# DLRM tower: four table selections of the next pair brought forward, PSUM half-banks for them, and id loads split into five parts

A Trainium2 kernel in raw Bass, reviewed for correctness before it was run.

## The reference

~~~python
import numpy as np
import jax
import jax.numpy as jnp
def _softmax(x, axis=-1):
    return jax.nn.softmax(x, axis=axis)
def _gelu(x):
    return jax.nn.gelu(x, approximate=True)
def _silu(x):
    return jax.nn.silu(x)
def _sigmoid(x):
    return jax.nn.sigmoid(x)
def _layernorm(x, axis=-1, eps=1e-05):
    m = jnp.mean(x, axis=axis, keepdims=True)
    v = jnp.var(x, axis=axis, keepdims=True)
    return (x - m) / jnp.sqrt(v + eps)
def _scatter_add(tgt, idx, src, axis=0):
    return tgt.at[idx].add(src)
def _segment_sum(src, seg, n):
    return jax.ops.segment_sum(src, seg, n)
kernel_name = 'mk_dlrm_tower_d1_rec_r8_e66ad3'
def setup_inputs(seed: int=0):
    np.random.seed(seed)
    _w = jnp.asarray
    def _rec_inputs():
        import jax
        import jax.numpy as jnp
        _tk = jax.random.key(seed)
        ids = jnp.stack([jax.random.randint(jax.random.fold_in(_tk, 200 + f), (2048,), 0, v, jnp.int32) for f, v in enumerate([12500, 1250, 1250, 1250, 1000, 1000, 1250, 12500, 12500, 125000, 12500, 1000, 1250, 1000, 12500, 12500, 1000, 1250, 1000, 12500, 1000, 1250, 1000, 1000, 12500, 1250])], axis=1)
        tbl_0 = 0.05 * jax.random.normal(jax.random.fold_in(_tk, 500 + 0), (12500, 128), jnp.float32)
        tbl_1 = 0.05 * jax.random.normal(jax.random.fold_in(_tk, 500 + 1), (1250, 128), jnp.float32)
        tbl_2 = 0.05 * jax.random.normal(jax.random.fold_in(_tk, 500 + 2), (1250, 128), jnp.float32)
        tbl_3 = 0.05 * jax.random.normal(jax.random.fold_in(_tk, 500 + 3), (1250, 128), jnp.float32)
        tbl_4 = 0.05 * jax.random.normal(jax.random.fold_in(_tk, 500 + 4), (1000, 128), jnp.float32)
        tbl_5 = 0.05 * jax.random.normal(jax.random.fold_in(_tk, 500 + 5), (1000, 128), jnp.float32)
        tbl_6 = 0.05 * jax.random.normal(jax.random.fold_in(_tk, 500 + 6), (1250, 128), jnp.float32)
        tbl_7 = 0.05 * jax.random.normal(jax.random.fold_in(_tk, 500 + 7), (12500, 128), jnp.float32)
        tbl_8 = 0.05 * jax.random.normal(jax.random.fold_in(_tk, 500 + 8), (12500, 128), jnp.float32)
        tbl_9 = 0.05 * jax.random.normal(jax.random.fold_in(_tk, 500 + 9), (125000, 128), jnp.float32)
        tbl_10 = 0.05 * jax.random.normal(jax.random.fold_in(_tk, 500 + 10), (12500, 128), jnp.float32)
        tbl_11 = 0.05 * jax.random.normal(jax.random.fold_in(_tk, 500 + 11), (1000, 128), jnp.float32)
        tbl_12 = 0.05 * jax.random.normal(jax.random.fold_in(_tk, 500 + 12), (1250, 128), jnp.float32)
        tbl_13 = 0.05 * jax.random.normal(jax.random.fold_in(_tk, 500 + 13), (1000, 128), jnp.float32)
        tbl_14 = 0.05 * jax.random.normal(jax.random.fold_in(_tk, 500 + 14), (12500, 128), jnp.float32)
        tbl_15 = 0.05 * jax.random.normal(jax.random.fold_in(_tk, 500 + 15), (12500, 128), jnp.float32)
        tbl_16 = 0.05 * jax.random.normal(jax.random.fold_in(_tk, 500 + 16), (1000, 128), jnp.float32)
        tbl_17 = 0.05 * jax.random.normal(jax.random.fold_in(_tk, 500 + 17), (1250, 128), jnp.float32)
        tbl_18 = 0.05 * jax.random.normal(jax.random.fold_in(_tk, 500 + 18), (1000, 128), jnp.float32)
        tbl_19 = 0.05 * jax.random.normal(jax.random.fold_in(_tk, 500 + 19), (12500, 128), jnp.float32)
        tbl_20 = 0.05 * jax.random.normal(jax.random.fold_in(_tk, 500 + 20), (1000, 128), jnp.float32)
        tbl_21 = 0.05 * jax.random.normal(jax.random.fold_in(_tk, 500 + 21), (1250, 128), jnp.float32)
        tbl_22 = 0.05 * jax.random.normal(jax.random.fold_in(_tk, 500 + 22), (1000, 128), jnp.float32)
        tbl_23 = 0.05 * jax.random.normal(jax.random.fold_in(_tk, 500 + 23), (1000, 128), jnp.float32)
        tbl_24 = 0.05 * jax.random.normal(jax.random.fold_in(_tk, 500 + 24), (12500, 128), jnp.float32)
        tbl_25 = 0.05 * jax.random.normal(jax.random.fold_in(_tk, 500 + 25), (1250, 128), jnp.float32)
        _rk = jax.random.fold_in(_tk, 7)
        r_dense_features = -0.000520686 + 1.00062 * jax.random.normal(jax.random.fold_in(_rk, 101), (2048, 128), jnp.float32)
        W_top1 = 0.0405887 * jax.random.normal(jax.random.fold_in(_tk, 801), (607, 512), jnp.float32)
        W_top2 = 0.0441942 * jax.random.normal(jax.random.fold_in(_tk, 802), (512, 256), jnp.float32)
        W_top3 = 0.0625 * jax.random.normal(jax.random.fold_in(_tk, 803), (256, 1), jnp.float32)
        b_top1 = jnp.zeros((512,), jnp.float32)
        b_top2 = jnp.zeros((256,), jnp.float32)
        return (r_dense_features, ids, tbl_0, tbl_1, tbl_2, tbl_3, tbl_4, tbl_5, tbl_6, tbl_7, tbl_8, tbl_9, tbl_10, tbl_11, tbl_12, tbl_13, tbl_14, tbl_15, tbl_16, tbl_17, tbl_18, tbl_19, tbl_20, tbl_21, tbl_22, tbl_23, tbl_24, tbl_25, W_top1, b_top1, W_top2, b_top2, W_top3)
    r_dense_features, ids, tbl_0, tbl_1, tbl_2, tbl_3, tbl_4, tbl_5, tbl_6, tbl_7, tbl_8, tbl_9, tbl_10, tbl_11, tbl_12, tbl_13, tbl_14, tbl_15, tbl_16, tbl_17, tbl_18, tbl_19, tbl_20, tbl_21, tbl_22, tbl_23, tbl_24, tbl_25, W_top1, b_top1, W_top2, b_top2, W_top3 = _rec_inputs()
    def _L0_rec_setup():
        import jax, jax.numpy as jnp
        import numpy as np
        F = 26
        B, D = (2048, 128)
        _IU0, _IU1 = np.triu_indices(F + 1, k=1)
        _IU0 = jnp.asarray(_IU0)
        _IU1 = jnp.asarray(_IU1)
        key = jax.random.key(seed)
        k1, k2 = jax.random.split(key)
        dense_features = jax.random.normal(k1, (B, D), dtype=jnp.float32)
        sparse_features = jax.random.normal(k2, (B, F, D), dtype=jnp.float32)
        return {'dense_features': dense_features, 'sparse_features': sparse_features}
    _L0_rec_all = _L0_rec_setup()
    _L0_rec_in = {k: v for k, v in _L0_rec_all.items() if k in ()}
    del _L0_rec_all
    return {'r_dense_features': r_dense_features, 'ids': ids, 'tbl_0': tbl_0, 'tbl_1': tbl_1, 'tbl_2': tbl_2, 'tbl_3': tbl_3, 'tbl_4': tbl_4, 'tbl_5': tbl_5, 'tbl_6': tbl_6, 'tbl_7': tbl_7, 'tbl_8': tbl_8, 'tbl_9': tbl_9, 'tbl_10': tbl_10, 'tbl_11': tbl_11, 'tbl_12': tbl_12, 'tbl_13': tbl_13, 'tbl_14': tbl_14, 'tbl_15': tbl_15, 'tbl_16': tbl_16, 'tbl_17': tbl_17, 'tbl_18': tbl_18, 'tbl_19': tbl_19, 'tbl_20': tbl_20, 'tbl_21': tbl_21, 'tbl_22': tbl_22, 'tbl_23': tbl_23, 'tbl_24': tbl_24, 'tbl_25': tbl_25, 'W_top1': W_top1, 'b_top1': b_top1, 'W_top2': W_top2, 'b_top2': b_top2, 'W_top3': W_top3}
def reference(r_dense_features, ids, tbl_0, tbl_1, tbl_2, tbl_3, tbl_4, tbl_5, tbl_6, tbl_7, tbl_8, tbl_9, tbl_10, tbl_11, tbl_12, tbl_13, tbl_14, tbl_15, tbl_16, tbl_17, tbl_18, tbl_19, tbl_20, tbl_21, tbl_22, tbl_23, tbl_24, tbl_25, W_top1, b_top1, W_top2, b_top2, W_top3):
    import jax
    import jax.numpy as jnp
    def _L0_rec_ref(dense_features, sparse_features):
        import jax, jax.numpy as jnp
        import numpy as np
        F = 26
        B, D = (2048, 128)
        _IU0, _IU1 = np.triu_indices(F + 1, k=1)
        _IU0 = jnp.asarray(_IU0)
        _IU1 = jnp.asarray(_IU1)
        combined = jnp.concatenate([dense_features[:, None, :], sparse_features], axis=1)
        interactions = jnp.einsum('bfd,bgd->bfg', combined, combined)
        interactions_flat = interactions[:, _IU0, _IU1]
        return jnp.concatenate([dense_features, interactions_flat], axis=1)
    e = jnp.stack([tbl_0[ids[:, 0]], tbl_1[ids[:, 1]], tbl_2[ids[:, 2]], tbl_3[ids[:, 3]], tbl_4[ids[:, 4]], tbl_5[ids[:, 5]], tbl_6[ids[:, 6]], tbl_7[ids[:, 7]], tbl_8[ids[:, 8]], tbl_9[ids[:, 9]], tbl_10[ids[:, 10]], tbl_11[ids[:, 11]], tbl_12[ids[:, 12]], tbl_13[ids[:, 13]], tbl_14[ids[:, 14]], tbl_15[ids[:, 15]], tbl_16[ids[:, 16]], tbl_17[ids[:, 17]], tbl_18[ids[:, 18]], tbl_19[ids[:, 19]], tbl_20[ids[:, 20]], tbl_21[ids[:, 21]], tbl_22[ids[:, 22]], tbl_23[ids[:, 23]], tbl_24[ids[:, 24]], tbl_25[ids[:, 25]]], axis=1)
    z = _L0_rec_ref(r_dense_features, e)
    z = z.reshape(z.shape[0], -1)
    h = jnp.concatenate([z, r_dense_features], axis=1)
    h = jnp.maximum(h @ W_top1 + b_top1, 0.0)
    h = jnp.maximum(h @ W_top2 + b_top2, 0.0)
    y = h @ W_top3
    return y
_drawn_inputs = setup_inputs
def setup_inputs(seed=0):
    import zlib
    import numpy as np
    out = dict(_drawn_inputs(seed))
    spreads = {'b_top1': (0.0, 0.1), 'b_top2': (0.0, 0.1)}
    factors = {}
    for name, (base, spread) in spreads.items():
        noise = np.random.default_rng([zlib.crc32(name.encode()), seed]).standard_normal(out[name].shape)
        drawn = base * np.exp(spread * noise) if base else spread * noise
        out[name] = jnp.asarray(drawn.astype(out[name].dtype))
    for name, factor in factors.items():
        out[name] = (out[name] * factor).astype(out[name].dtype)
    return out
~~~

## The kernel before

This version passed the check below.

~~~python
from contextlib import ExitStack
import concourse.bass as bass
from concourse import mybir
F32 = mybir.dt.float32
I32 = mybir.dt.int32
U32 = mybir.dt.uint32
F32R = mybir.dt.float32r
ALU = mybir.AluOpType
ACT = mybir.ActivationFunctionType
B, D, F = 2048, 128, 26
C = F + 1
T = 128
PAIR = 2 * T
NP = B // PAIR
N1, N2 = 512, 256
QUAD = 4
GS = T // 4
COLS = 2
EACH = 4 // COLS
WIDE = 128 // COLS
BLK = EACH * C
BLKC = EACH * F
GB = 8
NG = GS // GB
NH = NG // 2
RISE = WIDE * (COLS - 1) + BLK
HALF = C // 2
RPC = 9
KP = RPC * HALF
NCH = C * HALF // KP
M1, M2 = N1 // 128, N2 // 128
SEL = 9
VS = 1000
VC = -(-VS // 128)
VP = VS // VC
SPRAY = VP // 16 * 16
RAW = 6
ORDER = list(range(RAW, SEL)) + list(range(RAW))
RING = 3
EARLY = 2
FIRST = 3
PARTS = (0, 2, 5, SEL)
NGATHER = F - SEL
QUADS = [range(k, min(k + QUAD, NGATHER)) for k in range(0, NGATHER, QUAD)]
NQ = len(QUADS)
HIGH = -(1 << 12)
def feature_order(sizes):
    last = [n for n in range(F) if sizes[n] == VS][-SEL:]
    return [n for n in range(F) if n not in last] + last
def pair_rows():
    rows = [C * p + k for p in range(C - 1) for k in range(HALF)]
    return rows + list(range(HALF, 2 * HALF))
def selections(q, first, second):
    if first:
        starts = [0] + [FIRST + p * (SEL - FIRST) // (NQ - 1) for p in range(NQ)]
        return range(starts[q], starts[q + 1])
    n, early = NQ, EARLY if second else 1
    if not second:
        q, n = q - 1, n - 1
        if q < 0:
            return range(0)
    return range(early + q * (SEL - early) // n, early + (q + 1) * (SEL - early) // n)
def program(nc, x_t, ids, ids_t, tables, w_dense, w_pairs, b1, w2, b2, w3, out):
    ctx = ExitStack()
    with ctx:
        def sb(name, shape, dt=F32):
            return ctx.enter_context(nc.sbuf_tensor(name, shape, dt))
        def ps(name):
            return ctx.enter_context(nc.psum_tensor(name, [128, 512], F32))
        def sem(name):
            return ctx.enter_context(nc.semaphore(name))
        square = nc.dram_tensor("square", (C * F, PAIR), F32, kind="Internal").ap()
        ident = sb("ident", [128, 128])
        index = sb("index", [T, 2 * NP * F], I32)
        rows = [sb(f"rows{a}", [T, NGATHER, D]) for a in range(2)]
        feats = [sb(f"feats{a}", [D, GS, 4, C]) for a in range(2)]
        both_prods = sb("prods", [128, 2 * BLKC * GS])
        prods = [both_prods[:, a * BLKC * GS:(a + 1) * BLKC * GS].rearrange("p (c g) -> p c g", c=BLKC)
                 for a in range(2)]
        pairs_h2 = sb("pairs_h2", [128, (NCH + M2) * PAIR])
        pairs = pairs_h2[0:KP, 0:NCH * PAIR].rearrange("p (c s) -> p c s", c=NCH)
        h2 = pairs_h2[:, NCH * PAIR:].rearrange("p (m s) -> p m s", m=M2)
        weights = sb("weights", [128, (NCH + 1) * N1 + M1 * N2])
        wpairs = weights[0:KP, 0:NCH * N1].rearrange("p (c n) -> p c n", c=NCH)
        wdense = weights[:, NCH * N1:(NCH + 1) * N1]
        w2s = weights[:, (NCH + 1) * N1:].rearrange("p (k n) -> p k n", k=M1)
        ids_all = [sb(f"ids_all{b}", [128, SEL, PAIR], I32) for b in range(2)]
        row_of = sb("row_of", [128, VC], I32)
        onehot = [sb(f"onehot{k}", [128, VC, PAIR], F32R) for k in range(RING)]
        high = [sb(f"high{k}", [128, VC, D], F32R) for k in range(SEL)]
        low = [sb(f"low{k}", [128, VC, D], F32R) for k in range(SEL)]
        dense = sb("dense", [D, B])
        h1 = sb("h1", [128, M1, PAIR])
        masked = h1.rearrange("p m s -> p (m s)").rearrange("p (c d) -> p c d", c=VC)
        wagain = pairs_h2[:, NCH * PAIR:]
        w3s = sb("w3s", [128, M2])
        b1s = sb("b1s", [128, M1])
        b2s = sb("b2s", [128, M2])
        y = sb("y", [T, B // T])
        spare = sb("spare", [128, VC * D])
        homes = [both_prods[:, k * VC * D:(k + 1) * VC * D] for k in range(3)]
        homes += [pairs_h2[:, 0:VC * D], weights[:, 0:VC * D], weights[:, VC * D:2 * VC * D],
                  weights[:, 2 * VC * D:], dense[:, B - VC * D:], spare[:, :]]
        piece = [homes[ORDER.index(k)].rearrange("p (c d) -> p c d", c=VC) for k in range(SEL)]
        p_turn = [ps(f"p_turn{k}") for k in range(2)]
        p_pair = ctx.enter_context(nc.psum_tensor("p_gram", [128, 2, 512], F32))
        p_gram = [p_pair[:, k, :] for k in range(2)]
        p_sel = [ps(f"p_sel{k}") for k in range(2)]
        p_mlp = ps("p_mlp")
        p_rows = ps("p_rows")
        def bank1(m, tail):
            return (p_turn + p_sel)[m] if tail else p_mlp
        def bank2(m, tail):
            return p_gram[m] if tail else p_mlp
        s_zero = sem("s_zero")
        s_ident = sem("s_ident")
        s_row_of = sem("s_row_of")
        s_rows_kept = sem("s_rows_kept")
        s_first_dense = sem("s_first_dense")
        s_dense = sem("s_dense")
        s_weights = sem("s_weights")
        s_late = sem("s_late")
        s_wdense = sem("s_wdense")
        s_table = [sem(f"s_table{k}") for k in range(SEL)]
        s_masked = sem("s_masked")
        s_high = sem("s_high")
        s_low = sem("s_low")
        s_index = sem("s_index")
        s_rows = [[sem(f"s_rows{a}_{q}") for q in range(NQ)] for a in range(2)]
        s_turned = sem("s_turned")
        s_feats = sem("s_feats")
        s_fdense = sem("s_fdense")
        s_ids_all = [sem(f"s_ids_all{b}") for b in range(2)]
        s_first_ids = [sem(f"s_first_ids{n}") for n in range(len(PARTS) - 2)] + [s_ids_all[0]]
        s_onehot = sem("s_onehot")
        s_sel = sem("s_sel")
        s_fsel = sem("s_fsel")
        s_gram = sem("s_gram")
        s_prods = sem("s_prods")
        s_stored = [sem(f"s_stored{a}") for a in range(2)]
        s_pairs = sem("s_pairs")
        s_last = [sem(f"s_last{c}") for c in range(NCH)]
        s_h1 = sem("s_h1")
        s_h1r = sem("s_h1r")
        s_h2 = sem("s_h2")
        s_h2r = sem("s_h2r")
        s_y = sem("s_y")
        s_yr = sem("s_yr")
        s_out = sem("s_out")
        s_passed = sem("s_passed")
        def store_quarter(queue, a, js):
            for j in js:
                dst = square.rearrange("(f g) s -> f g s", g=F)
                lo = a * T + j * GS
                at, part = WIDE * (j // EACH) + C * (j % EACH), F * (j % EACH)
                queue.dma_start(dst[:, :, lo:lo + GS], prods[a][at:at + C, part:part + F, :]).then_inc(s_stored[a], 16)
        def load_chunks(queue, tiles, chunks):
            at, n = tiles[0] * T, len(tiles) * T
            for c in chunks:
                done = s_last[min(c, NCH - 1)] if tiles == (1,) else s_pairs
                k = min(RPC, C - 1 - c * RPC)
                if c < NCH:
                    src = bass.AP(square.tensor, C * RPC * c * PAIR + at,
                                  [[C * PAIR, k], [PAIR, HALF], [1, n]])
                    queue.dma_start(pairs[0:k * HALF, c, at:at + n], src).then_inc(done, 16)
                else:
                    src = bass.AP(square.tensor, HALF * PAIR + at, [[PAIR, HALF], [1, n]])
                    queue.dma_start(pairs[KP - HALF:KP, NCH - 1, at:at + n], src).then_inc(done, 16)
        block = ctx.enter_context(nc.Block())
        @block.sync
        def _(sp):
            def load_ids_all(i, b):
                src = ids_t[bass.ds(i, 1), :].to_broadcast([128, SEL * PAIR])
                sp.dma_start(ids_all[b].rearrange("p k s -> p (k s)"), src).then_inc(s_ids_all[b], 16)
            def load_first_ids(n):
                ks = slice(PARTS[n], PARTS[n + 1])
                src = ids_t[0:1, ks.start * PAIR:ks.stop * PAIR].to_broadcast([128, (ks.stop - ks.start) * PAIR])
                sp.dma_start(ids_all[0][:, ks, :].rearrange("p k s -> p (k s)"), src)\
                  .then_inc(s_first_ids[n], 16)
            def load_weights():
                sp.wait_ge(s_low, ORDER.index(2) + 1)
                sp.sem_inc(s_passed, 1)
                sp.dma_start(wdense[:, :], w_dense[0, :, :]).then_inc(s_weights, 16)
                sp.dma_start(wagain, w_dense[1, :, :]).then_inc(s_weights, 16)
                sp.dma_start(wpairs[:, :, :], w_pairs.rearrange("c p n -> p c n")).then_inc(s_weights, 16)
                sp.dma_start(w3s[:, :], w3).then_inc(s_weights, 16)
                sp.dma_start(b1s[:, :], b1).then_inc(s_weights, 16)
                sp.dma_start(b2s[:, :], b2).then_inc(s_weights, 16)
            def load_late():
                sp.wait_ge(s_low, SEL)
                sp.sem_inc(s_passed, 1)
                sp.dma_start(w2s[:, :, :], w2.rearrange("(k p) n -> p k n", p=128)).then_inc(s_late, 16)
                sp.dma_start(dense[:, B - VC * D:], x_t[:, B - VC * D:]).then_inc(s_late, 16)
            sp.dma_start(index[:, :], ids).then_inc(s_index, 16)
            load_first_ids(0)
            for k in range(SEL):
                t = tables[F - 1 - k].rearrange("(p c) d -> p c d", c=VC)
                raw = piece[k]
                for p in (slice(0, SPRAY), slice(SPRAY, VP)):
                    sp.dma_start(raw[p, :, :], t[p, :, :]).then_inc(s_table[k], 16)
                if k < 2:
                    load_first_ids(k + 1)
                if k == 1:
                    sp.dma_start(dense[:, 0:PAIR], x_t[:, 0:PAIR]).then_inc(s_first_dense, 16)
            load_ids_all(1, 1)
            sp.dma_start(dense[:, PAIR:B - VC * D], x_t[:, PAIR:B - VC * D]).then_inc(s_dense, 16)
            def store(i, a, first=False, js=range(4)):
                sp.wait_ge(s_prods, (2 * i + a + 1) * NG)
                sp.sem_inc(s_passed, 1)
                if a == 0 and not first:
                    sp.wait_ge(s_pairs, 64 * i)
                store_quarter(sp, a, js)
            def read_back(i, tiles, first=False, chunks=range(NCH + 1)):
                for a in tiles:
                    sp.wait_ge(s_stored[a], 64 * i + 64)
                    sp.sem_inc(s_passed, 1)
                if not first:
                    sp.wait_ge(s_h1, M1 * i)
                load_chunks(sp, tiles, chunks)
            def pair(i, b, first=False, second=False, last=False, late=False):
                if not first:
                    store(i - 1, 1, first=second)
                    read_back(i - 1, (0, 1), first=second)
                if second:
                    load_late()
                store(i, 0, first=first)
                if not (last or late):
                    sp.wait_ge(s_onehot, SEL * (i + 1))
                    sp.sem_inc(s_passed, 1)
                    load_ids_all(i + 2, b)
                if first:
                    load_weights()
                if last:
                    read_back(i, (0,))
            pair(0, 0, first=True)
            pair(1, 1, second=True)
            with sp.Fori(1, NP // 2 - 1) as h:
                for b in range(2):
                    pair(2 * h + b, b)
            pair(NP - 2, 0, late=True)
            pair(NP - 1, 1, last=True)
            store(NP - 1, 1, js=(0, 1))
            read_back(NP - 1, (1,), chunks=(0, 1))
            sp.wait_ge(s_yr, NP + 1)
            sp.dma_start(out, y[:, :]).then_inc(s_out, 16)
            sp.wait_ge(s_out, 16)
        @block.gpsimd
        def _(pool):
            def pair(i, first=False):
                for a in range(2):
                    for q, quad in enumerate(QUADS):
                        if not first:
                            pool.wait_ge(s_turned, NQ * (2 * i - 2 + a) + q + 1)
                            pool.sem_inc(s_passed, 1)
                        for f in quad:
                            pool.indirect_dma_start(
                                out=rows[a][:, f, :], out_offset=None, in_=tables[f],
                                in_offset=bass.IndirectOffsetOnAxis(
                                    ap=index[:, (2 * i + a) * F + f:(2 * i + a) * F + f + 1].bitcast(U32), axis=0),
                            ).then_inc(s_rows[a][q], 16)
            pool.iota(row_of[:, :], pattern=[[1, VC]], base=0, channel_multiplier=VC).then_inc(s_row_of, 1)
            pool.wait_ge(s_zero, 1)
            pool.affine_select(out=ident[:, :], in_=ident[:, :], compare_op=ALU.not_equal, fill=1.0,
                               base=0, pattern=[[-1, 128]], channel_multiplier=1).then_inc(s_ident, 1)
            pool.wait_ge(s_index, 16)
            pair(0, first=True)
            for i in range(1, NP):
                pair(i)
        @block.tensor
        def _(pe):
            def turn(i, a, q, first=False):
                n = NQ * (2 * i + a) + q
                quad = QUADS[q]
                pe.wait_ge(s_rows[a][q], 16 * len(quad) * (i + 1))
                if not (first and a == 0 and q < 2):
                    pe.wait_ge(s_feats, n - 1)
                for k, f in enumerate(quad):
                    mm = pe.transpose(p_turn[(NQ * a + q) % 2][:, k * T:k * T + T], rows[a][:, f, :],
                                      ident[:, :])
                mm.then_inc(s_turned, 1)
            def select_raw(k):
                pe.wait_ge(s_table[k], 32)
                pe.wait_ge(s_onehot, k + 1)
                if k >= 2:
                    pe.wait_ge(s_fsel, k - 1)
                for c in range(VC):
                    mm = pe.matmul(p_sel[k % 2][:, 0:PAIR], piece[k][0:VP, c, :],
                                   onehot[k % RING][0:VP, c, :].bitcast(F32),
                                   start=(c == 0), stop=(c == VC - 1))
                mm.then_inc(s_sel, 1)
            def select(i, k, first=False, second=False):
                n = SEL * i + k
                if first and k < RAW:
                    select_raw(k)
                    return
                pe.wait_ge(s_onehot, n + 1)
                if first or second:
                    pe.wait_ge(s_high, ORDER.index(k) + 1)
                    pe.wait_ge(s_low, ORDER.index(k) + 1)
                if not (first and k < 2):
                    pe.wait_ge(s_fsel, n - 1 if SEL % 2 == 0 or k > 0 else n)
                for c in range(VC):
                    hot = onehot[k % RING][0:VP, c, :]
                    for part in (high, low):
                        mm = pe.matmul(p_sel[k % 2][:, 0:PAIR], part[k][0:VP, c, :], hot,
                                       start=(c == 0 and part is high),
                                       stop=(c == VC - 1 and part is low))
                mm.then_inc(s_sel, 1)
            def gram(i, a, banks):
                t = 2 * i + a
                if 0 in banks:
                    pe.wait_ge(s_feats, NQ * (t + 1))
                    pe.wait_ge(s_fsel, SEL * (i + 1))
                    pe.wait_ge(s_fdense, t + 1)
                for b in banks:
                    n = NG * t + b
                    if not (isinstance(n, int) and n < 2):
                        pe.wait_ge(s_prods, n - 1)
                    for k in range(GB):
                        for tile in range(COLS):
                            js = slice(EACH * tile, EACH * tile + EACH)
                            group = feats[a][:, GB * b + k, js, :].rearrange("d j f -> d (j f)")
                            mm = pe.matmul(p_gram[b % 2][WIDE * tile:WIDE * tile + BLK, BLKC * k:BLKC * k + BLKC], group,
                                           feats[a][:, GB * b + k, js, 1:C], start=True, stop=True)
                    mm.then_inc(s_gram, 1)
            def layer1(i, m, first=False):
                if m >= 1:
                    pe.wait_ge(s_h1r, M1 * i + m)
                elif not first:
                    pe.wait_ge(s_yr, i)
                cols = slice(128 * m, 128 * m + 128)
                pe.matmul(bank1(m, False)[:, 0:PAIR], wdense[:, cols], dense[:, bass.ds(i * PAIR, PAIR)],
                          start=True, stop=False)
                if m == 0:
                    pe.wait_ge(s_pairs, 64 * (i + 1))
                for c in range(NCH):
                    mm = pe.matmul(bank1(m, False)[:, 0:PAIR], wpairs[:, c, cols], pairs[:, c, :],
                                   start=False, stop=(c == NCH - 1))
                mm.then_inc(s_h1, 1)
            def layer1_dense(tile):
                for m in range(M1):
                    pe.matmul(bank1(m, True)[:, 0:T], wdense[:, 128 * m:128 * m + 128],
                              dense[:, tile * T:tile * T + T], start=True, stop=False)
            def layer1_pairs(own, last=False):
                for c in range(NCH):
                    if last:
                        pe.wait_ge(s_last[c], 32 if c == NCH - 1 else 16)
                    elif c == 0:
                        pe.wait_ge(s_pairs, 64 * NP)
                    for m in range(M1):
                        mm = pe.matmul(bank1(m, True)[:, 0:T], wpairs[:, c, 128 * m:128 * m + 128],
                                       pairs[:, c, own], start=False, stop=(c == NCH - 1))
                        if c == NCH - 1:
                            mm.then_inc(s_h1, 1)
            def layer2(u, own, blocks=range(M2), tail=False):
                if not tail:
                    pe.wait_ge(s_h1r, M1 * (u + 1))
                for m in blocks:
                    if not tail and m >= 1:
                        pe.wait_ge(s_h2r, M2 * u + m)
                    for k in range(M1):
                        if tail and m == 0:
                            pe.wait_ge(s_h1r, M1 * u + k + 1)
                        mm = pe.matmul(bank2(m, tail)[:, 0:own.stop - own.start],
                                       w2s[:, k, 128 * m:128 * m + 128], h1[:, k, own],
                                       start=(k == 0), stop=(k == M1 - 1))
                    mm.then_inc(s_h2, 1)
            def layer3(u, own):
                for a in range(own.start // T, own.stop // T):
                    for k in range(M2):
                        if a == own.start // T and (k == 0 or own.stop - own.start == T):
                            pe.wait_ge(s_h2r, M2 * u + (k + 1 if own.stop - own.start == T else M2))
                        mm = pe.matmul(p_mlp[:, a:a + 1], h2[:, k, a * T:a * T + T], w3s[:, k:k + 1],
                                       start=(k == 0), stop=(k == M2 - 1))
                mm.then_inc(s_y, 1)
            both = slice(0, PAIR)
            def pair(i, first=False, second=False, last=False):
                if second:
                    gram(0, 1, range(NG))
                for q in range(NQ):
                    if first:
                        for k in selections(q, first, second):
                            select(i, k, first, second)
                    turn(i, 0, q, first)
                    if q < 2 and not (first or second):
                        gram(i - 1, 1, range(NH * q, NH * q + (NH + 1) // 2))
                        if q == 0:
                            select(i, 0)
                        gram(i - 1, 1, range(NH * q + (NH + 1) // 2, NH * q + NH))
                    for k in selections(q, first, second) if not first else ():
                        select(i, k, first, second)
                if second:
                    pe.wait_ge(s_weights, 96)
                    pe.wait_ge(s_wdense, 1)
                    pe.wait_ge(s_dense, 16)
                for q in range(NQ):
                    turn(i, 1, q, first)
                    if q < 2:
                        for m in range(2 * q, 2 * q + 2):
                            if not first:
                                layer1(i - 1, m, first=second)
                            gram(i, 0, range(NH * m // 2, NH * (m + 1) // 2))
                    if first and q < EARLY:
                        select(1, q, second=True)
                    if q == 2 and second:
                        pe.wait_ge(s_late, 32)
                    if q in (2, 3) and not first:
                        layer2(i - 1, both, (q - 2,))
                    if q == NQ - 1 and not (first or last):
                        layer3(i - 1, both)
            pe.wait_ge(s_ident, 1)
            pair(0, first=True)
            pair(1, second=True)
            with pe.Fori(2, NP - 1) as i:
                pair(i)
            pair(NP - 1, last=True)
            gram(NP - 1, 1, range(NG))
            layer1_dense(2 * (NP - 1))
            layer3(NP - 2, both)
            layer1_pairs(slice(0, T))
            pe.wait_ge(s_prods, 2 * NP * NG)
            layer2(NP - 1, slice(0, T), tail=True)
            layer1_dense(2 * NP - 1)
            pe.wait_ge(s_yr, NP - 1)
            layer3(NP - 1, slice(0, T))
            layer1_pairs(slice(T, PAIR), last=True)
            layer2(NP, slice(T, PAIR), tail=True)
            pe.wait_ge(s_yr, NP)
            layer3(NP, slice(T, PAIR))
        @block.scalar
        def _(act):
            def keep(i, a, q, first=False):
                quad = QUADS[q]
                act.wait_ge(s_turned, NQ * (2 * i + a) + q + 1)
                dst = feats[a][:, :, :, 1 + quad[0]:1 + quad[-1] + 1].rearrange("d g j f -> d f j g")
                src = p_turn[(NQ * a + q) % 2][:, 0:len(quad) * T].rearrange("d (f j g) -> d f j g", j=4, g=GS)
                nc.scalar.activation(dst, src, ACT.Copy).then_inc(s_feats, 1)
            def high_bits(k):
                act.wait_ge(s_masked, ORDER.index(k) + 1)
                nc.scalar.activation(high[k][0:VP, :, :], masked[0:VP, :, :], ACT.Copy).then_inc(s_high, 1)
            def keep_dense(i, a):
                src = dense[:, bass.ds((2 * i + a) * T, T)].rearrange("d (j g) -> d j g", j=4)
                nc.scalar.activation(feats[a][:, :, :, 0].rearrange("d g j -> d j g"), src,
                                     ACT.Copy).then_inc(s_fdense, 1)
            def keep_selected(i, k, first=False):
                f = C - 1 - k
                if k == 0 and not first:
                    act.wait_ge(s_gram, NG * 2 * i)
                act.wait_ge(s_sel, SEL * i + k + 1)
                for a in range(2):
                    src = p_sel[k % 2][:, a * T:a * T + T].rearrange("d (j g) -> d j g", j=4)
                    ins = nc.scalar.activation(feats[a][:, :, :, f].rearrange("d g j -> d j g"), src, ACT.Copy)
                ins.then_inc(s_fsel, 1)
            def keep_prods(i, a, banks, first=False):
                t = 2 * i + a
                if first:
                    act.wait_ge(s_low, 3)
                if banks[0] == 0 and not first:
                    act.wait_ge(s_stored[a], 64 * i)
                for b in banks:
                    act.wait_ge(s_gram, NG * t + b + 1)
                    src = p_gram[b % 2][0:RISE, 0:GB * BLKC].rearrange("p (g c) -> p c g", g=GB)
                    nc.scalar.activation(prods[a][0:RISE, :, GB * b:GB * b + GB], src, ACT.Copy)\
                      .then_inc(s_prods, 1)
            def pair(i, first=False, second=False):
                if not first:
                    act.wait_ge(s_gram, NG * (2 * i - 1))
                keep_dense(i, 0)
                if second:
                    keep_prods(0, 1, range(NG), first=True)
                    high_bits(4)
                for q in range(NQ):
                    if first:
                        for k in selections(q, first, second):
                            if RAW <= k + 2 < SEL:
                                high_bits(k + 2)
                            keep_selected(i, k, first)
                    keep(i, 0, q, first)
                    if not (first or second) and q < 2:
                        keep_prods(i - 1, 1, range(NH * q, NH * q + NH))
                    if second and q == 0:
                        for k in range(EARLY):
                            keep_selected(i, k)
                        high_bits(5)
                    if q == 1 and not (first or second):
                        keep_selected(i, 0)
                    for k in selections(q, first, second) if not first else ():
                        keep_selected(i, k, first)
                keep_dense(i, 1)
                for q in range(NQ):
                    if first and q != 3:
                        high_bits(min(q, 3))
                    keep(i, 1, q, first)
                    if q < 2:
                        keep_prods(i, 0, range(NH * q, NH * q + NH), first=first)
            act.wait_ge(s_first_dense, 16)
            pair(0, first=True)
            act.wait_ge(s_dense, 16)
            pair(1, second=True)
            act.wait_ge(s_late, 32)
            with act.Fori(2, NP) as i:
                pair(i)
            keep_prods(NP - 1, 1, range(NG))
            act.wait_ge(s_prods, 2 * NP * NG)
            store_quarter(act, 1, (2, 3))
            act.wait_ge(s_stored[1], 64 * NP)
            load_chunks(act, (1,), (2, 3))
        @block.vector
        def _(dve):
            def split_high(k):
                dve.wait_ge(s_table[k], 32)
                if k != ORDER[0]:
                    dve.wait_ge(s_low, ORDER.index(k))
                raw = piece[k]
                nc.vector.tensor_scalar(masked[0:VP, :, :].bitcast(I32), raw[0:VP, :, :].bitcast(I32),
                                        HIGH, None, ALU.bitwise_and).then_inc(s_masked, 1)
            def split_low(k):
                dve.wait_ge(s_masked, ORDER.index(k) + 1)
                dve.wait_ge(s_high, ORDER.index(k) + 1)
                if k < RAW:
                    dve.wait_ge(s_sel, k + 1)
                raw = piece[k]
                nc.vector.tensor_tensor(low[k][0:VP, :, :], raw[0:VP, :, :], masked[0:VP, :, :],
                                        ALU.subtract).then_inc(s_low, 1)
            def make_onehot(i, b, k, first=False):
                if first and k in PARTS:
                    dve.wait_ge(s_first_ids[PARTS.index(k)], 16)
                elif k == 0:
                    dve.wait_ge(s_ids_all[b], 16 * (i // 2 + 1) if isinstance(i, int) else 8 * (i - b) + 16)
                if k >= RING:
                    dve.wait_ge(s_sel, SEL * i + k - RING + 1)
                elif k == 0 and not first:
                    dve.wait_ge(s_sel, SEL * i)
                at = ids_all[b][:, k, :]
                at = bass.AP(at.tensor, at.offset, [list(at.ap[0]), [0, VC], [1, PAIR]])
                of = p_rows[:, 0:VC].bitcast(I32)
                of = bass.AP(of.tensor, of.offset, [list(of.ap[0]), [1, VC], [0, PAIR]])
                nc.vector.tensor_tensor(onehot[k % RING][:, :, :], at, of, ALU.is_equal).then_inc(s_onehot, 1)
            def relu1(u, own, m, tail=False):
                dve.wait_ge(s_h1, M1 * u + m + 1)
                nc.vector.tensor_scalar(h1[:, m, own], bank1(m, tail)[:, 0:own.stop - own.start],
                                        b1s[:, m:m + 1], 0.0, ALU.add, ALU.max).then_inc(s_h1r, 1)
            def relu2(u, own, m, tail=False):
                dve.wait_ge(s_h2, M2 * u + m + 1)
                nc.vector.tensor_scalar(h2[:, m, own], bank2(m, tail)[:, 0:own.stop - own.start],
                                        b2s[:, m:m + 1], 0.0, ALU.add, ALU.max).then_inc(s_h2r, 1)
            def result(u, tile, own):
                own = slice(own.start // T, own.stop // T)
                dve.wait_ge(s_y, u + 1)
                nc.vector.tensor_copy(y[:, bass.ds(tile, own.stop - own.start)], p_mlp[:, own])\
                         .then_inc(s_yr, 1)
            nc.vector.memset(ident[:, :], 0.0).then_inc(s_zero, 1)
            nc.vector.memset(p_pair[32:64, :, :], 0.0)
            dve.wait_ge(s_row_of, 1)
            nc.vector.tensor_copy(p_rows[:, 0:VC].bitcast(I32), row_of[:, :]).then_inc(s_rows_kept, 1)
            dve.wait_ge(s_rows_kept, 1)
            for k in range(RAW):
                make_onehot(0, 0, k, first=True)
            for k in range(RAW, SEL):
                split_high(k)
                make_onehot(0, 0, k, first=True)
                split_low(k)
            def pair(i, b, second=False, last=False):
                own = slice(0, PAIR)
                for k in range(RING, SEL):
                    if second and k < RAW:
                        split_high(k)
                    make_onehot(i, b, k)
                    if second and k < RAW:
                        split_low(k)
                if second:
                    dve.wait_ge(s_weights, 96)
                    nc.vector.tensor_tensor(wdense[:, :], wdense[:, :], wagain, ALU.add)\
                             .then_inc(s_wdense, 1)
                for m in range(M1):
                    relu1(i - 1, own, m)
                    if m % 2 == 1 and not last:
                        make_onehot(i + 1, 1 - b, m // 2)
                for m in range(M2):
                    relu2(i - 1, own, m)
                result(i - 1, 2 * (i - 1), own)
                if not last:
                    for k in range(M1 // 2, RING):
                        make_onehot(i + 1, 1 - b, k)
            for k in range(RING):
                split_high(k)
                make_onehot(1, 1, k)
                split_low(k)
            pair(1, 1, second=True)
            with dve.Fori(1, NP // 2 - 1) as h:
                for b in range(2):
                    pair(2 * h + b, b)
            pair(NP - 2, 0)
            pair(NP - 1, 1, last=True)
            for a in range(2):
                own = slice(a * T, a * T + T)
                for m in range(M1):
                    relu1(NP - 1 + a, own, m, tail=True)
                for m in range(M2):
                    relu2(NP - 1 + a, own, m, tail=True)
                result(NP - 1 + a, 2 * (NP - 1) + a, own)
def kernel(**inputs):
    import numpy as np
    import concourse.bacc as bacc
    from concourse.bass_utils import run_bass_kernel_spmd
    w1 = np.asarray(inputs["W_top1"])
    order = feature_order([inputs[f"tbl_{n}"].shape[0] for n in range(F)])
    place = [0] + [1 + n for n in order]
    f, g = np.triu_indices(C, k=1)
    row_of = {(int(p), int(q)): D + n for n, (p, q) in enumerate(zip(f, g))}
    rows = [row_of[tuple(sorted((place[r // F], place[r % F + 1])))] for r in pair_rows()]
    ids = np.asarray(inputs["ids"])[:, order]
    arrays = {
        "in_x_t": np.ascontiguousarray(np.asarray(inputs["r_dense_features"]).T),
        "in_ids": np.ascontiguousarray(ids.reshape(2 * NP, T, F).transpose(1, 0, 2).reshape(T, 2 * NP * F)),
        "in_ids_t": np.ascontiguousarray(ids.T[:F - 1 - SEL:-1].reshape(SEL, NP, PAIR).transpose(1, 0, 2)
                                         .reshape(NP, SEL * PAIR)),
        "in_w_dense": np.ascontiguousarray(np.stack([w1[0:D], w1[D + len(f):]])),
        "in_w_pairs": np.ascontiguousarray(w1[rows].reshape(NCH, KP, N1)),
        "in_b1": np.ascontiguousarray(np.asarray(inputs["b_top1"]).reshape(M1, 128).T),
        "in_w2": np.ascontiguousarray(inputs["W_top2"]),
        "in_b2": np.ascontiguousarray(np.asarray(inputs["b_top2"]).reshape(M2, 128).T),
        "in_w3": np.ascontiguousarray(np.asarray(inputs["W_top3"]).reshape(M2, 128).T),
    }
    for n in range(F):
        arrays[f"in_table_{n}"] = np.ascontiguousarray(inputs[f"tbl_{order[n]}"])
    nc = bacc.Bacc("TRN2", target_bir_lowering=False, num_devices=1)
    ap = {k: nc.dram_tensor(k, a.shape, mybir.dt.from_np(a.dtype), kind="ExternalInput").ap()
          for k, a in arrays.items()}
    out = nc.dram_tensor("out_y", (T, B // T), F32, kind="ExternalOutput").ap()
    program(nc, ap["in_x_t"], ap["in_ids"], ap["in_ids_t"], [ap[f"in_table_{n}"] for n in range(F)],
            ap["in_w_dense"], ap["in_w_pairs"], ap["in_b1"], ap["in_w2"], ap["in_b2"], ap["in_w3"],
            out)
    r = run_bass_kernel_spmd(nc, [arrays], core_ids=[0])
    return np.ascontiguousarray(r.results[0]["out_y"].T).reshape(B, 1)
~~~

## The change

The change issues the first four one-hot selections of pair i+1 during the second half of pair i, so that the tensor engine has work while layers 1 and 2 wait for the vector engine. Their results are held two to a PSUM bank, in halves chosen by `place`, until the scalar engine copies them out in the next pair. The ids of pair i+2 now arrive in five parts. Each part is loaded once its slots of `ids_all` have been read, so that the one-hot masks can be built earlier.

~~~diff
--- before.py
+++ after.py
@@ -36,9 +36,10 @@
 SPRAY = VP // 16 * 16
 RAW = 6
 ORDER = list(range(RAW, SEL)) + list(range(RAW))
 RING = 3
-EARLY = 2
+IDS_PARTS = -(-SEL // 2)
+HELD = 4
 FIRST = 3
 PARTS = (0, 2, 5, SEL)
 NGATHER = F - SEL
 QUADS = [range(k, min(k + QUAD, NGATHER)) for k in range(0, NGATHER, QUAD)]
@@ -53,14 +54,15 @@
 def selections(q, first, second):
     if first:
         starts = [0] + [FIRST + p * (SEL - FIRST) // (NQ - 1) for p in range(NQ)]
         return range(starts[q], starts[q + 1])
-    n, early = NQ, EARLY if second else 1
-    if not second:
-        q, n = q - 1, n - 1
-        if q < 0:
-            return range(0)
-    return range(early + q * (SEL - early) // n, early + (q + 1) * (SEL - early) // n)
+    start = 1 if second else 2
+    q, n = q - start, NQ - start
+    if q < 0:
+        return range(0)
+    return range(HELD + q * (SEL - HELD) // n, HELD + (q + 1) * (SEL - HELD) // n)
+def place(k, first):
+    return (k // 2, k % 2) if k < HELD and not first else (k % 2, 0)
 def program(nc, x_t, ids, ids_t, tables, w_dense, w_pairs, b1, w2, b2, w3, out):
     ctx = ExitStack()
     with ctx:
         def sb(name, shape, dt=F32):
@@ -176,8 +178,15 @@
                 ks = slice(PARTS[n], PARTS[n + 1])
                 src = ids_t[0:1, ks.start * PAIR:ks.stop * PAIR].to_broadcast([128, (ks.stop - ks.start) * PAIR])
                 sp.dma_start(ids_all[0][:, ks, :].rearrange("p k s -> p (k s)"), src)\
                   .then_inc(s_first_ids[n], 16)
+            def load_ids_part(i, b, p):
+                ks = slice(2 * p, min(2 * p + 2, SEL))
+                seen = (4, 6, 8, 9, 10)[p]
+                sp.wait_ge(s_onehot, SEL * (i - 2) + seen)
+                sp.sem_inc(s_passed, 1)
+                src = ids_t[bass.ds(i, 1), ks.start * PAIR:ks.stop * PAIR].to_broadcast([128, (ks.stop - ks.start) * PAIR])
+                sp.dma_start(ids_all[b][:, ks, :].rearrange("p k s -> p (k s)"), src).then_inc(s_ids_all[b], 16)
             def load_weights():
                 sp.wait_ge(s_low, ORDER.index(2) + 1)
                 sp.sem_inc(s_passed, 1)
                 sp.dma_start(wdense[:, :], w_dense[0, :, :]).then_inc(s_weights, 16)
@@ -217,18 +226,22 @@
                 if not first:
                     sp.wait_ge(s_h1, M1 * i)
                 load_chunks(sp, tiles, chunks)
             def pair(i, b, first=False, second=False, last=False, late=False):
+                more = not (last or late)
                 if not first:
                     store(i - 1, 1, first=second)
+                if more and not first:
+                    load_ids_part(i + 2, b, 0)
+                if not first:
                     read_back(i - 1, (0, 1), first=second)
+                for p in range(not first, IDS_PARTS - 1) if more else ():
+                    load_ids_part(i + 2, b, p)
                 if second:
                     load_late()
                 store(i, 0, first=first)
-                if not (last or late):
-                    sp.wait_ge(s_onehot, SEL * (i + 1))
-                    sp.sem_inc(s_passed, 1)
-                    load_ids_all(i + 2, b)
+                if more:
+                    load_ids_part(i + 2, b, IDS_PARTS - 1)
                 if first:
                     load_weights()
                 if last:
                     read_back(i, (0,))
@@ -296,14 +309,19 @@
                 pe.wait_ge(s_onehot, n + 1)
                 if first or second:
                     pe.wait_ge(s_high, ORDER.index(k) + 1)
                     pe.wait_ge(s_low, ORDER.index(k) + 1)
-                if not (first and k < 2):
-                    pe.wait_ge(s_fsel, n - 1 if SEL % 2 == 0 or k > 0 else n)
+                if first and k >= 2 or k > HELD:
+                    pe.wait_ge(s_fsel, n - 1)
+                elif not first and k == 0:
+                    pe.wait_ge(s_fsel, n)
+                elif not first and k == HELD:
+                    pe.wait_ge(s_fsel, n - 2)
+                bank, half = place(k, first)
                 for c in range(VC):
                     hot = onehot[k % RING][0:VP, c, :]
                     for part in (high, low):
-                        mm = pe.matmul(p_sel[k % 2][:, 0:PAIR], part[k][0:VP, c, :], hot,
+                        mm = pe.matmul(p_sel[bank][:, half * PAIR:half * PAIR + PAIR], part[k][0:VP, c, :], hot,
                                        start=(c == 0 and part is high),
                                        stop=(c == VC - 1 and part is low))
                 mm.then_inc(s_sel, 1)
             def gram(i, a, banks):
@@ -382,12 +400,9 @@
                         for k in selections(q, first, second):
                             select(i, k, first, second)
                     turn(i, 0, q, first)
                     if q < 2 and not (first or second):
-                        gram(i - 1, 1, range(NH * q, NH * q + (NH + 1) // 2))
-                        if q == 0:
-                            select(i, 0)
-                        gram(i - 1, 1, range(NH * q + (NH + 1) // 2, NH * q + NH))
+                        gram(i - 1, 1, range(NH * q, NH * q + NH))
                     for k in selections(q, first, second) if not first else ():
                         select(i, k, first, second)
                 if second:
                     pe.wait_ge(s_weights, 96)
@@ -399,14 +414,18 @@
                         for m in range(2 * q, 2 * q + 2):
                             if not first:
                                 layer1(i - 1, m, first=second)
                             gram(i, 0, range(NH * m // 2, NH * (m + 1) // 2))
-                    if first and q < EARLY:
+                            if m % 2 == 0 and not (first or last):
+                                select(i + 1, q)
+                    if first and q < HELD:
                         select(1, q, second=True)
                     if q == 2 and second:
                         pe.wait_ge(s_late, 32)
                     if q in (2, 3) and not first:
                         layer2(i - 1, both, (q - 2,))
+                        if not last:
+                            select(i + 1, q)
                     if q == NQ - 1 and not (first or last):
                         layer3(i - 1, both)
             pe.wait_ge(s_ident, 1)
             pair(0, first=True)
@@ -446,10 +465,12 @@
                 f = C - 1 - k
                 if k == 0 and not first:
                     act.wait_ge(s_gram, NG * 2 * i)
                 act.wait_ge(s_sel, SEL * i + k + 1)
+                bank, half = place(k, first)
                 for a in range(2):
-                    src = p_sel[k % 2][:, a * T:a * T + T].rearrange("d (j g) -> d j g", j=4)
+                    at = half * PAIR + a * T
+                    src = p_sel[bank][:, at:at + T].rearrange("d (j g) -> d j g", j=4)
                     ins = nc.scalar.activation(feats[a][:, :, :, f].rearrange("d g j -> d j g"), src, ACT.Copy)
                 ins.then_inc(s_fsel, 1)
             def keep_prods(i, a, banks, first=False):
                 t = 2 * i + a
@@ -477,14 +498,16 @@
                             keep_selected(i, k, first)
                     keep(i, 0, q, first)
                     if not (first or second) and q < 2:
                         keep_prods(i - 1, 1, range(NH * q, NH * q + NH))
+                    if not first and q == (0 if second else 1):
+                        for k in range(HELD // 2):
+                            keep_selected(i, k)
                     if second and q == 0:
-                        for k in range(EARLY):
+                        high_bits(5)
+                    if not first and q == (1 if second else 2):
+                        for k in range(HELD // 2, HELD):
                             keep_selected(i, k)
-                        high_bits(5)
-                    if q == 1 and not (first or second):
-                        keep_selected(i, 0)
                     for k in selections(q, first, second) if not first else ():
                         keep_selected(i, k, first)
                 keep_dense(i, 1)
                 for q in range(NQ):
@@ -525,9 +548,10 @@
             def make_onehot(i, b, k, first=False):
                 if first and k in PARTS:
                     dve.wait_ge(s_first_ids[PARTS.index(k)], 16)
                 elif k == 0:
-                    dve.wait_ge(s_ids_all[b], 16 * (i // 2 + 1) if isinstance(i, int) else 8 * (i - b) + 16)
+                    dve.wait_ge(s_ids_all[b], 16 + 16 * IDS_PARTS * (i // 2) if isinstance(i, int)
+                                else 8 * IDS_PARTS * (i - b) + 16)
                 if k >= RING:
                     dve.wait_ge(s_sel, SEL * i + k - RING + 1)
                 elif k == 0 and not first:
                     dve.wait_ge(s_sel, SEL * i)
@@ -561,29 +585,30 @@
                 make_onehot(0, 0, k, first=True)
                 split_low(k)
             def pair(i, b, second=False, last=False):
                 own = slice(0, PAIR)
-                for k in range(RING, SEL):
+                for k in range(HELD, SEL):
                     if second and k < RAW:
                         split_high(k)
                     make_onehot(i, b, k)
                     if second and k < RAW:
                         split_low(k)
+                if not last:
+                    make_onehot(i + 1, 1 - b, 0)
                 if second:
                     dve.wait_ge(s_weights, 96)
                     nc.vector.tensor_tensor(wdense[:, :], wdense[:, :], wagain, ALU.add)\
                              .then_inc(s_wdense, 1)
                 for m in range(M1):
                     relu1(i - 1, own, m)
                     if m % 2 == 1 and not last:
-                        make_onehot(i + 1, 1 - b, m // 2)
+                        make_onehot(i + 1, 1 - b, m // 2 + 1)
                 for m in range(M2):
                     relu2(i - 1, own, m)
+                    if m == 0 and not last:
+                        make_onehot(i + 1, 1 - b, HELD - 1)
                 result(i - 1, 2 * (i - 1), own)
-                if not last:
-                    for k in range(M1 // 2, RING):
-                        make_onehot(i + 1, 1 - b, k)
-            for k in range(RING):
+            for k in range(HELD):
                 split_high(k)
                 make_onehot(1, 1, k)
                 split_low(k)
             pair(1, 1, second=True)
~~~

## The check

The check is the build for the chip, then a run in the instruction-level simulator with its race detector on. The run must end, and the outputs must be finite and agree with the reference within bounds. The ways it can end:

A. it passes
B. a data race: two accesses to the same memory (SBUF, PSUM or DRAM) that nothing orders, a PSUM bank conflict among them
C. a semaphore race: a wait that different increments can meet, or an increment or clear that is not ordered with a wait and can change what the wait sees
D. deadlock or hang: instructions wait on each other for ever, whether the build finds the cycle, the simulator stops, or the run times out
E. NaN or inf turns up in an output or on the way
F. wrong values: finite, but they differ from the reference by more than the check allows
G. a read of memory that was never written or still holds another tile's data, or an access out of bounds
H. the build refuses the kernel: no space, an operand or instruction that the hardware rules do not allow, or a check of the builder such as low-precision accumulation
I. the chip stops the program with an error

## The review, before the run

**PSUM `p_sel`.** The tensor engine writes it and the scalar engine reads it.
- Selections 0 and 1 share bank 0, and 2 and 3 share bank 1. The groups run one after another, so the second `start` clears only written-bits of a finished group, and its data stays.
- `select(i, 0)` waits for `s_fsel >= 9i`, so every copy of the previous pair is done.
- k=4 waits for 9i+2, so copies 0 and 1 have left bank 0. k=5 waits for 9i+4, so copies 2 and 3 have left bank 1. k=6..8 wait for copy k-2.
- `keep_selected(i, 0)` waits for `s_gram >= 8i`. That gram follows selections 0..3 in tensor-engine order, so no half is read while the other half of its bank is written. Safe.

**`onehot` ring.** n mod 3 continues across pairs because SEL is 9. k=0 waits for `s_sel >= 9i`, and k=3 waits for 9i+1. Safe.

**Deadlock, start-up.**
- `select(1, 3)` needs `s_high >= 7`, that is `high_bits(3)`, which the scalar engine runs at q=4 after `keep(0,1,3)`. `turn(0,1,3)` is issued before the select, so this closes.
- `make_onehot(1,1,3)` needs `s_sel >= 10`, which is `select(1,0)`. That needs only low/high count 4.

**Deadlock, steady state.**
- `make_onehot(i+1, 0)` needs `select(i, 8)`, which lies in the first half of pair i and depends on no relu of that pair.
- Mask 1 follows relu1(1), mask 2 follows relu1(3), and mask 3 follows relu2(0). Each precedes the select that needs it.
- The sync engine's last part waits for `s_onehot` 9i+10, which is mask (i+1, 0). The ids for that mask were issued one pair earlier. No cycle found.

**Selection coverage.** Second pair: 0..3 early, then 4, 5, 6, 7–8. Steady pairs: 0..3 early, then 4, 5–6, 7–8. The last pair issues no select for pair 8. Both engines agree.

**`ids_all` data.** Part p holds k=2p and 2p+1. Its thresholds 4, 6, 8, 9, 10 are each at least the count that proves those slots were read. Safe.

**`s_ids_all` totals.** Each buffer gets 16, then 80 per later pair. Pair 2 waits for 96, pair 7 for 256, and the register form 40(i-b)+16 agrees.

**`s_ids_all[0]` at start-up: least trust.** `s_first_ids` ends in `[s_ids_all[0]]`, so the third initial load, k=5..8 of pair 0, adds its 16 to `s_ids_all[0]`. The vector engine waits for it at k=5: `dve.wait_ge(s_first_ids[PARTS.index(k)], 16)`.

In pair 0 the sync engine now runs `for p in range(not first, IDS_PARTS - 1)` from p=0. Part 0 of pair 2 waits only for `s_onehot >= 0 + 4`, meaning masks 0..3 of pair 0. Those masks have waited for the first two initial loads, not the third. Part 0 can therefore be issued, and can add 16 to `s_ids_all[0]`, before mask 5 has passed its wait for 16.

Two DMAs of 16 each can then be outstanding on one semaphore with a wait for 16. The wait can be met by part 0, or by a mix of both, while slots 5..8 are not yet loaded. Both run on the sync queue, but the Trainium skill's page "DMA: Bandwidth & Descriptors" says completion is not FIFO per issuing engine and that DMAs in flight need separate semaphores.

The old version issued its reload after `s_onehot >= 9`, hence after mask 5's wait. Later reloads are sound: part 0 of pair i+2 waits for mask (i, 3), which follows the full-count wait at mask (i, 0). Part 1 in pair 0 needs count 6, so it too follows the wait. Only this first reload is exposed.

In actual timing the early load probably lands first, so values would likely be right. A checker of ordering should still object.

**Build and numerics.** `EARLY` has no remaining use. The local `place` in `kernel` does not affect `program`. Slices stay inside 512 columns. The arithmetic is unchanged.

A 0.27, B 0.06, C 0.57, D 0.05, E 0.005, F 0.015, G 0.01, H 0.015, I 0.005.

Forecast: C.

## The result

The version failed with a semaphore race.

~~~text
SemaphoreRace: DVE (I-3413) waits for semaphore $135 s_ids_all0 >= 16, which can be met by SP (I-59) (incremented it to 16) and also by SP (I-79) (incremented it to 32): on hardware the wait may pass after either.
~~~

On a Trainium2 chip this version had given the right result.

## Why

The semaphore `s_ids_all[0]` has two jobs at start-up. The line `s_first_ids = [sem(f"s_first_ids{n}") for n in range(len(PARTS) - 2)] + [s_ids_all[0]]` makes the third initial id load, slots 5 to 8 of pair 0, signal on it. The reloads of the same buffer for pairs 2, 4 and 6 signal on it as well.

Only one wait on this semaphore asks for 16. It is `dve.wait_ge(s_first_ids[PARTS.index(k)], 16)` at k=5 of pair 0, since `PARTS = (0, 2, 5, SEL)`. The k=0 wait for pair 2 asks for 16 + 16·5·1 = 96. The wait in the message is therefore the k=5 wait.

The two increments can be counted out, taking one number per sync-engine instruction. If I-59 is `load_first_ids(2)`, the next instructions are:
- the load of `dense[:, 0:PAIR]` (60);
- fourteen table loads for k=2 to 8 (61 to 74);
- `load_ids_all(1, 1)` (75);
- the remaining `dense` load (76);
- a wait (77), a `sem_inc` (78) and a DMA (79).

I-79 is thus the DMA of `load_ids_part(2, 0, 0)`, the first reload part.

That part is issued after `sp.wait_ge(s_onehot, SEL * (i - 2) + seen)` with i=2 and seen=4, that is, after masks 0 to 3 of pair 0. Of the three initial id loads, those masks waited for the first two and not the third. Mask 5, which performs the wait for 16, may not have started. Both increments can then be outstanding while the vector engine waits, and nothing fixes which one satisfies it. Part 1 needs a count of 6, which comes after mask 5, so it cannot take part. That agrees with the message, which names only 16 and 32.

The threshold 4 is enough for the buffer, because part 0 overwrites slots 0 and 1 and masks 0 and 1 have read them. It is too low for the semaphore. The old code reloaded all nine slots after `sp.wait_ge(s_onehot, SEL * (i + 1))`, a count of 9 in pair 0, so mask 5's wait was always past.

The same threshold is sound elsewhere. Buffer 1 has its first wait at k=0 of pair 1, and its part 0 needs count 13, which is mask (1, 3). Later reloads likewise follow the k=0 wait of their pair.

No repair is shown. A small one is to make part 0 of the first reload (i equal to 2) wait for `s_onehot` 6 instead of 4; not run. Count 6 is mask 5's own increment, made after its wait has passed, so the second increment is ordered behind the wait. This would cure the fault rather than silence the check. It adds no new deadlock: in pair 0, part 1 follows part 0 directly on the same engine and already waits for 6. Giving the third initial load its own semaphore would also work, but buffer 0's later totals would each fall by 16; not run.

The changes to `place`, the half banks, the order of selections and the mask order on the vector engine play no part in this message. The evidence does not settle whether the checker would report something else once this is removed.

## On a chip

The version gave the right result on a trn2 chip, so no harm was seen. The page "DMA: Bandwidth & Descriptors" of the Trainium skill says engines finish independently and that two DMAs in flight on one semaphore can fill a wait early, so masks 5 to 8 of pair 0 could in principle be built from ids not yet landed. The code makes this unlikely, because fourteen table loads and three other loads are issued between the two DMAs.

## The review in hindsight

The review was right, and named the wait, both DMAs and the missing order. The deciding step was to read `+ [s_ids_all[0]]` as an alias and then ask which masks the new threshold of 4 proves: "Those masks have waited for the first two initial loads, not the third."

It kept two questions about one threshold apart. Slots 0 and 1 were free to overwrite, so their data was safe, yet the semaphore was not free to be incremented.

It also compared the old reload threshold of 9 and showed why part 1 and the later reloads are sound. That narrowed the fault to the two increments the tool reported. Its remark that the early load probably lands first fits the chip result.

## What to carry to other kernels

When one load is split into parts that start earlier, check each part's start condition twice: that its bytes have been read, and, for every earlier wait on its completion semaphore, that the wait has already passed or that the loads it counts have fully landed. List all users of that semaphore, aliases included, because a start-up load may share it with the steady-state loads. The Trainium skill's DMA page advises one semaphore per in-flight slot; if one is shared, a DMA that an earlier wait does not count must be issued only after something that follows that wait, or after its issuer has waited for the full count of the DMAs which that wait counts.
